# A change to a kernel

A Trainium2 kernel in raw Bass. Each change is traced through the code before it is run; then its result is given, and at the end why.

## The inputs

From the reference program:

~~~python
kernel_name = 'mk_audio_tower_d1_tok_audfeat1024_r4_37e0f7'
~~~

The reference program's inputs, by name, type and shape:

~~~text
x: float32 [32, 375, 256]
L0_tok_h0: float32 [8]
L0_attn_W_qkv: float32 [768, 256]
L0_ffn_w1: float32 [256, 1024]
L0_ffn_b1: float32 [1024]
L0_ffn_w2: float32 [1024, 256]
L0_ffn_b2: float32 [256]
~~~

## The kernel

This version passes the check below.

~~~python
from contextlib import ExitStack
import numpy as np
import concourse.bass as bass
from concourse import mybir
F32 = mybir.dt.float32
F32R = mybir.dt.float32r
I32 = mybir.dt.int32
ALU = mybir.AluOpType
ACT = mybir.ActivationFunctionType
AX = mybir.AxisListType
P = 128
TAPS = 8
BLOCKS, BLOCK, LANE = 4, 25, 32
PACK = BLOCKS * BLOCK
GROUP = 4
COLS = GROUP * PACK
QUANT = 256.0
SEG = 64
ROUND_Q = 1.5 * 2.0 ** 23 / QUANT
ONE_PART = 15.9
class Group:
    def __init__(self, pairs, rest):
        self.rest = rest
        self.par = rest % 2
        self.pairs = pairs
        self.n = 2 * pairs + rest
        self.half = pairs + rest // 2
    def __add__(self, d):
        return Group(self.pairs, self.rest + d)
def after(eng, sem, count):
    if not isinstance(count, int) or count > 0:
        eng.wait_ge(sem, count)
def audio_layer(nc, x, h0, w_qkv, w1, b1, w2, b2, out):
    B, N, D = x.shape
    NOUT = out.shape[1]
    FF = w1.shape[1]
    DC, FC = D // P, FF // P
    HALF = FC // 2
    NG = B // GROUP
    SCALE = float(D) ** -0.5
    EPS = 1e-5
    assert B == NG * GROUP and BLOCK * (BLOCKS - 1) < NOUT <= PACK and D == 2 * P
    n_mid = (N + TAPS - 1) // 2
    mid0 = [2 * BLOCK * j - (TAPS - 2) for j in range(BLOCKS)]
    in0 = [2 * m - (TAPS - 2) for m in mid0]
    MID = 2 * BLOCK + TAPS - 2
    x_rows = [112, 128, 128, 96]
    x_row = [0, in0[1], in0[2], N - x_rows[3]]
    variant = [0, 1, 1, 2]
    band_of = [0, 1, 3]
    band_at = [0, x_rows[0], x_rows[0] + x_rows[1]]
    SECOND = band_at[2] + x_rows[3]
    BAND = SECOND + LANE
    x_v = x.rearrange("(g b) n d -> g n b d", b=GROUP)
    out_v = out.rearrange("(g b) n d -> g n b d", b=GROUP)
    out_rows = [min(BLOCK, NOUT - BLOCK * j) for j in range(BLOCKS)]
    with ExitStack() as ctx:
        def sb(name, shape, dt=F32):
            return ctx.enter_context(nc.sbuf_tensor(name, shape, dt))
        def sem(name):
            return ctx.enter_context(nc.semaphore(name))
        ident = sb("ident", [P, P])
        taps = sb("taps", [MID, TAPS])
        lowpass = sb("lowpass", [P, 3, LANE])
        qk_h, qk_l = sb("qk_h", [P, DC, D], F32R), sb("qk_l", [P, DC, D], F32R)
        wv_h, wv_l = sb("wv_h", [P, DC, D], F32R), sb("wv_l", [P, DC, D], F32R)
        w1_h, w1_l = sb("w1_h", [P, DC, FF], F32R), sb("w1_l", [P, DC, FF], F32R)
        w2_h, w2_l = sb("w2_h", [P, FC, D], F32R), sb("w2_l", [P, FC, D], F32R)
        b1_s = sb("b1_s", [FC, P])
        b1_q = sb("b1_q", [P, FC])
        b2_s = sb("b2_s", [1, D])
        b2_h, b2_l = sb("b2_h", [1, D], F32R), sb("b2_l", [1, D], F32R)
        ones = sb("ones", [1, P], F32R)
        eps = sb("eps", [P, GROUP])
        minus_half = sb("minus_half", [P, GROUP])
        next_seg = sb("next_seg", [P, 1])
        round_q = sb("round_q", [P, 1])
        column = sb("column", [P, 1])
        bound = sb("bound", [1, 4])
        large = sb("large", [1, 1], I32)
        xs = sb("xs", [P, BLOCKS, GROUP, D])
        y = sb("y", [P, 2, GROUP, D])
        stats = sb("stats", [P, 2, GROUP, 6])
        moments = sb("moments", [P, 2, GROUP, 2])
        vareps = sb("vareps", [P, 2, GROUP])
        rstd = sb("rstd", [P, 2, GROUP])
        xn = sb("xn", [P, 2, GROUP, D])
        x1_h, x1_l = sb("x1_h", [P, DC, COLS], F32R), sb("x1_l", [P, DC, COLS], F32R)
        x2_h, x2_l = sb("x2_h", [P, DC, COLS], F32R), sb("x2_l", [P, DC, COLS], F32R)
        t_h, t_l = sb("t_h", [P, DC, GROUP * P], F32R), sb("t_l", [P, DC, GROUP * P], F32R)
        vs = sb("vs", [PACK, GROUP, D])
        top = sb("top", [P, GROUP])
        minus_top = sb("minus_top", [P, GROUP])
        probs = sb("probs", [P, GROUP, PACK])
        rowsum = sb("rowsum", [P, GROUP])
        rinv = sb("rinv", [P, GROUP])
        probs_t = sb("probs_t", [NOUT, GROUP, P])
        h1 = sb("h1", [P, 2, GROUP, D])
        kq = sb("kq", [P, 2, HALF, COLS], I32)
        seg = sb("seg", [P, 2, HALF, COLS], I32)
        g0 = sb("g0", [P, 2, HALF, COLS])
        g1 = sb("g1", [P, 2, HALF, COLS])
        gl_h, gl_l = sb("gl_h", [P, FC, GROUP * P], F32R), sb("gl_l", [P, FC, GROUP * P], F32R)
        rounded = sb("rounded", [P, GROUP, D])
        o = sb("o", [P, 2, GROUP, D])
        def raw(tile, chunks, n):
            return tile[:, :, :, :].bitcast(F32).rearrange("p q c n -> p (q c n)")[:, 0:chunks * n].rearrange(
                "p (c n) -> p c n", c=chunks)
        w1_raw, w1_sq, w2_raw, wqkv_raw = raw(g1, DC, FF), raw(kq, DC, FF), raw(g0, FC, D), raw(seg, 3 * DC, D)
        placed = raw(kq, TAPS, BAND)[0:MID, :, :]
        offset, bands = (y[0:MID, 1, :, :].rearrange("p b d -> p (b d)")[:, v * BAND:(v + 1) * BAND]
                         for v in range(2))
        b1_row = rounded[0:1, :, :].rearrange("p b d -> p (b d)")
        psA = ctx.enter_context(nc.psum_tensor("psA", [P, GROUP, D], F32))
        psB = ctx.enter_context(nc.psum_tensor("psB", [P, 2, 512], F32))
        psC = ctx.enter_context(nc.psum_tensor("psC", [P, 2, 512], F32))
        psH = ctx.enter_context(nc.psum_tensor("psH", [P, 2, 512], F32))
        tokens_B = psB[:, :, :].rearrange("p a (b d) -> p (a b) d", d=D)
        def packed(ap):
            return ap.rearrange("p c (k l) -> p (c k) l", l=LANE)[:, :, 0:BLOCK]
        cleared = sem("cleared"); consts = sem("consts"); small_in = sem("small_in"); h0_in = sem("h0_in")
        qkv_in = sem("qkv_in"); w1_in = sem("w1_in"); w2_in = sem("w2_in"); offsets_made = sem("offsets_made")
        taps_placed = sem("taps_placed"); bands_made = sem("bands_made"); lowpass_mm = sem("lowpass_mm")
        lowpass_made = sem("lowpass_made"); qk_mm = sem("qk_mm"); wv_mm = sem("wv_mm")
        qk_split = sem("qk_split"); wv_split = sem("wv_split"); w1_split = sem("w1_split"); b_made = sem("b_made")
        w2_split = sem("w2_split"); w1_squared = sem("w1_squared"); norms_mm = sem("norms_mm")
        bound_done = sem("bound_done"); large_ready = sem("large_ready")
        b1_mm = sem("b1_mm"); b1_made = sem("b1_made")
        x_in = sem("x_in"); conv_done = sem("conv_done"); y_ready = sem("y_ready")
        bn_done, moments_ready, vareps_done, rstd_ready, xn_ready, xt_done, xh_ready, xl_ready = (
            [sem(f"{what}_{n}") for n in (1, 2)] for what in (
                "bn_done", "moments_ready", "vareps_done", "rstd_ready", "xn_ready", "xt_done", "xh_ready", "xl_ready"))
        t_done = sem("t_done"); v_done = sem("v_done"); th_ready = sem("th_ready"); tl_ready = sem("tl_ready")
        v_ready = sem("v_ready"); s_done = sem("s_done"); top_done = sem("top_done"); mtop_ready = sem("mtop_ready")
        p_ready = sem("p_ready"); rinv_ready = sem("rinv_ready"); pt_done = sem("pt_done"); pt_ready = sem("pt_ready")
        pv_done = sem("pv_done"); h1_ready = sem("h1_ready")
        h_done = sem("h_done"); k_ready = sem("k_ready"); seg_ready = sem("seg_ready"); gelu_done = sem("gelu_done")
        rest_done = sem("rest_done"); part_done = sem("part_done"); slope_done = sem("slope_done"); line_done = sem("line_done")
        m_ready = sem("m_ready"); g_ready = sem("g_ready"); fo_done = sem("fo_done"); q_ready = sem("q_ready"); held = sem("held")
        fin_ready = sem("fin_ready"); o_free = [sem("o_free_0"), sem("o_free_1")]
        block = ctx.enter_context(nc.Block())
        def run(eng, iteration):
            def straight(i):
                iteration(Group(0, i), *(0 <= i + d < NG for d in (2, 1, 0, -1)))
            for i in (-2, -1, 0):
                straight(i)
            with eng.Fori(0, (NG - 3) // 2) as r:
                iteration(Group(r, 1), True, True, True, True)
                iteration(Group(r, 2), True, True, True, True)
            for i in range(1 + (NG - 3) // 2 * 2, NG + 1):
                straight(i)
        @block.sync
        def _(sp):
            def load(f):
                after(sp, conv_done, f.n)
                for j in range(BLOCKS):
                    sp.dma_start(xs[0:x_rows[j], j, :, :],
                                 x_v[f.n, x_row[j]:x_row[j] + x_rows[j], :, :]).then_inc(x_in, 16)
            def store(e):
                sp.wait_ge(fin_ready, 2 * e.n + 2)
                for j in range(BLOCKS):
                    sp.dma_start(out_v[e.n, BLOCK * j:BLOCK * j + out_rows[j], :, :],
                                 o[LANE * j:LANE * j + out_rows[j], e.par, :, :]).then_inc(o_free[e.par], 16)
            for par in range(2):
                sp.sem_inc(o_free[par], 1)
            sp.dma_start(taps[:, :], h0.partition_broadcast(MID)).then_inc(h0_in, 16)
            load(Group(0, 0))
            sp.dma_start(wqkv_raw, w_qkv.rearrange("(c p) d -> p c d", p=P)).then_inc(qkv_in, 16)
            sp.dma_start(b1_s[:, :], b1.rearrange("(c p) -> c p", p=P)).then_inc(small_in, 16)
            sp.dma_start(b1_row[:, :], b1.rearrange("(a f) -> a f", a=1)).then_inc(small_in, 16)
            sp.dma_start(b2_s[:, :], b2.rearrange("(a d) -> a d", a=1)).then_inc(small_in, 16)
            sp.dma_start(w1_raw, w1.rearrange("(c p) f -> p c f", p=P)).then_inc(w1_in, 16)
            sp.dma_start(w2_raw, w2.rearrange("(c p) d -> p c d", p=P)).then_inc(w2_in, 16)
            def iteration(k, loads, stores):
                if loads:
                    load(k + 3)
                if stores:
                    store(k + -1)
            for i in (-2, -1, 0):
                iteration(Group(0, i), True, False)
            with sp.Fori(0, (NG - 4) // 2) as r:
                iteration(Group(r, 1), True, True)
                iteration(Group(r, 2), True, True)
            for i in range(1 + (NG - 4) // 2 * 2, NG + 1):
                iteration(Group(0, i), i + 3 < NG, True)
            for par in range(2):
                sp.wait_ge(o_free[par], 16 * BLOCKS * (NG // 2) + 1)
        @block.gpsimd
        def _(pool):
            nc.gpsimd.memset(ident[:, :], 0.0).then_inc(cleared, 1)
            for v, j in enumerate(band_of):
                nc.gpsimd.iota(offset[:, band_at[v]:band_at[v] + x_rows[j]], [[1, x_rows[j]]],
                               base=x_row[j] - in0[j], channel_multiplier=-2,
                               allow_small_or_imprecise_dtypes=True)
            nc.gpsimd.iota(offset[:, SECOND:BAND], [[-2, LANE]], base=0, channel_multiplier=1,
                           allow_small_or_imprecise_dtypes=True).then_inc(cleared, 1)
            pool.wait_ge(cleared, 2)
            nc.gpsimd.affine_select(out=ident[:, :], in_=ident[:, :], compare_op=ALU.not_equal, fill=1.0,
                                    base=0, pattern=[[-1, P]], channel_multiplier=1).then_inc(consts, 1)
            nc.gpsimd.affine_select(out=offset[:, 0:x_rows[0]], in_=offset[:, 0:x_rows[0]],
                                    compare_op=ALU.is_ge, fill=-1.0, base=mid0[0],
                                    pattern=[[0, x_rows[0]]], channel_multiplier=1)
            nc.gpsimd.affine_select(out=offset[:, band_at[2]:SECOND], in_=offset[:, band_at[2]:SECOND],
                                    compare_op=ALU.is_ge, fill=-1.0, base=n_mid - 1 - mid0[3],
                                    pattern=[[0, x_rows[3]]], channel_multiplier=-1)
            nc.gpsimd.affine_select(out=offset[:, SECOND:BAND], in_=offset[:, SECOND:BAND],
                                    compare_op=ALU.is_ge, fill=-1.0, base=BLOCK - 1,
                                    pattern=[[-1, LANE]], channel_multiplier=0).then_inc(offsets_made, 1)
            nc.gpsimd.memset(eps[:, :], EPS)
            nc.gpsimd.memset(minus_half[:, :], -0.5).then_inc(consts, 1)
            pool.wait_ge(consts, 2)
            for tile in (t_h, t_l, gl_h, gl_l):
                last = nc.gpsimd.memset(tile[:, :, :].bitcast(F32), 0.0)
            last.then_inc(cleared, 1)
            def inverse_std(g, n):
                pool.wait_ge(moments_ready[n], g.n + 1)
                after(pool, xn_ready[n], g.n)
                nc.gpsimd.tensor_tensor(vareps[:, n, :], moments[:, n, :, 1], eps[:, :],
                                        ALU.add).then_inc(vareps_done[n], 1)
                pool.wait_ge(vareps_done[n], g.n + 1)
                nc.gpsimd.tensor_tensor(rstd[:, n, :], vareps[:, n, :], minus_half[:, :],
                                        ALU.pow).then_inc(rstd_ready[n], 1)
            def hold(f):
                pool.wait_ge(h1_ready, f.n + 1)
                pool.wait_ge(o_free[f.par], 16 * BLOCKS * f.half + 1)
                pool.nop(nofuse=True)
                nc.gpsimd.tensor_copy(o[:, f.par, :, :], h1[:, f.par, :, :]).then_inc(held, 1)
            def iteration(k, pre, attn, up, down):
                if pre:
                    inverse_std(k + 2, 0)
                if attn:
                    inverse_std(k + 1, 1)
                    hold(k + 1)
            run(pool, iteration)
        @block.scalar
        def _(act):
            def copy(dst, src, scale=1.0):
                return nc.scalar.activation(dst, src, ACT.Copy, scale=scale)
            act.wait_ge(lowpass_mm, 1)
            for v, j in enumerate(band_of):
                last = copy(lowpass[0:x_rows[j], v, :], psC[0:x_rows[j], 0, v * LANE:(v + 1) * LANE])
            last.then_inc(lowpass_made, 1)
            def weights():
                act.wait_ge(qk_mm, 1)
                copy(qk_h[:, :, :], psB[:, :, 0:D]).then_inc(qk_split, 1)
                act.wait_ge(wv_mm, 1)
                copy(wv_h[:, :, :], psH[:, 0, :].rearrange("p (c d) -> p c d", c=DC)).then_inc(wv_split, 1)
                act.wait_ge(b1_mm, 1)
                copy(b1_q[:, :], psH[:, 1, 0:FC], QUANT).then_inc(b1_made, 1)
            def ff_weights():
                act.wait_ge(w1_in, 16)
                nc.scalar.activation(w1_sq, w1_raw, ACT.Square).then_inc(w1_squared, 1)
                copy(w1_h[:, :, :], w1_raw).then_inc(w1_split, 1)
                act.wait_ge(w2_in, 16)
                copy(w2_h[:, :, :], w2_raw).then_inc(w2_split, 1)
                act.wait_ge(w1_split, 2)
                act.wait_ge(w2_split, 2)
                act.wait_ge(norms_mm, 1)
                act.wait_ge(b1_made, 1)
                act.wait_ge(cleared, 3)
                act.wait_ge(large_ready, 1)
                return act.value_load(large[0:1, 0:1], min_val=0, max_val=1)
            def copy_y(n):
                act.wait_ge(conv_done, n.n + 1)
                after(act, h1_ready, n.n - 1)
                copy(y[:, n.par, :, :], psA[:, :, :]).then_inc(y_ready, 1)
            def split_x(g, n, dst, src):
                act.wait_ge(xt_done[n], g.n + 1)
                if n == 0:
                    after(act, s_done, g.n)
                else:
                    after(act, h_done, FC * g.n)
                copy(dst[:, :, :].rearrange("p c (k l) -> p (c k) l", l=BLOCK), packed(src)).then_inc(xh_ready[n], 1)
            def split_t(f):
                act.wait_ge(t_done, f.n + 1)
                copy(t_h[:, :, :].rearrange("p c (k l) -> p c k l", l=LANE)[:, :, :, 0:BLOCK],
                     psC[:, :, 0:COLS].rearrange("p c (k l) -> p c k l", l=BLOCK)).then_inc(th_ready, 1)
            def copy_v(f):
                act.wait_ge(v_done, f.n + 1)
                after(act, pv_done, f.n)
                copy(vs[:, :, :], tokens_B[0:PACK, :, :]).then_inc(v_ready, 1)
            def softmax(f):
                act.wait_ge(mtop_ready, f.n + 1)
                after(act, pt_done, f.n)
                after(act, rinv_ready, f.n)
                for b in range(GROUP):
                    last = nc.scalar.activation(probs[:, b, 0:NOUT], psC[:, 0, b * P:b * P + NOUT], ACT.Exp,
                                                bias=minus_top[:, b:b + 1], scale=SCALE,
                                                accum_out=rowsum[:, b:b + 1])
                last.then_inc(p_ready, 1)
            def copy_p(f):
                act.wait_ge(pt_done, f.n + 1)
                after(act, pv_done, f.n)
                copy(probs_t[:, :, :], psC[0:NOUT, 1, :].rearrange("p (b n) -> p b n", b=GROUP)).then_inc(pt_ready, 1)
            def quantize(k, c):
                q = c // HALF
                act.wait_ge(h_done, FC * k.n + c + 1)
                if c % HALF == 0:
                    after(act, g_ready, 2 * k.n + q - 1)
                nc.scalar.activation(kq[:, q, c % HALF, :], psH[:, c % 2, 0:COLS], ACT.Identity,
                                     bias=b1_q[:, c:c + 1], scale=QUANT).then_inc(k_ready, 1)
            def gelu_starts(k, q):
                act.wait_ge(seg_ready, 2 * k.n + q + 1)
                nc.scalar.activation(g0[:, q, :, :], seg[:, q, :, :], ACT.Gelu, scale=1.0 / QUANT)
            def gelu_ends(k, q):
                nc.scalar.activation(g1[:, q, :, :], seg[:, q, :, :], ACT.Gelu, bias=next_seg[:, 0:1],
                                     scale=1.0 / QUANT).then_inc(gelu_done, 1)
            def unquantize(k, q, large_act):
                with act.If(large_act < 1):
                    act.wait_ge(m_ready, 2 * k.n + q + 1)
                    copy(gl_h[:, q * HALF:(q + 1) * HALF, :].rearrange("p c (k l) -> p (c k) l", l=LANE)[:, :, 0:BLOCK],
                         kq[:, q, :, :].rearrange("p c (k l) -> p (c k) l", l=BLOCK), 1.0 / QUANT).then_inc(g_ready, 1)
            def round_out(e, p):
                act.wait_ge(fo_done, GROUP * e.n + 2 * p + 2)
                nc.scalar.activation(rounded[:, 2 * p:2 * p + 2, :], tokens_B[:, 2 * p:2 * p + 2, :],
                                     ACT.Identity, bias=round_q[:, 0:1]).then_inc(q_ready, 1)
            large_act = [None]
            def iteration(k, pre, attn, up, down):
                n, f, e = k + 2, k + 1, k + -1
                first = k.n if isinstance(k.n, int) else None
                if attn:
                    split_t(f)
                    copy_v(f)
                if up:
                    quantize(k, 0)
                    quantize(k, 1)
                if attn:
                    softmax(f)
                if pre:
                    copy_y(n)
                if down:
                    unquantize(e, 1, large_act[0])
                if up:
                    quantize(k, 2)
                    quantize(k, 3)
                if attn:
                    copy_p(f)
                if up:
                    gelu_starts(k, 0)
                    gelu_ends(k, 0)
                if down:
                    round_out(e, 0)
                    round_out(e, 1)
                if up:
                    quantize(k, 4)
                    quantize(k, 5)
                if pre and first == -2:
                    weights()
                if pre:
                    split_x(n, 0, x1_h, psB[:, :, :])
                if up:
                    quantize(k, 6)
                    quantize(k, 7)
                    unquantize(k, 0, large_act[0])
                if attn:
                    split_x(f, 1, x2_h, psC[:, :, :])
                if up:
                    gelu_starts(k, 1)
                    gelu_ends(k, 1)
                if first == -1:
                    large_act[0] = ff_weights()
            run(act, iteration)
        @block.vector
        def _(dve):
            nc.vector.memset(ones[:, :].bitcast(F32), 1.0)
            nc.vector.memset(column[:, :], 1.0)
            nc.vector.memset(next_seg[:, :], SEG / QUANT)
            nc.vector.memset(round_q[:, :], ROUND_Q).then_inc(b_made, 1)
            dve.wait_ge(h0_in, 16)
            dve.wait_ge(offsets_made, 1)
            for s in range(TAPS):
                last = nc.vector.tensor_scalar(placed[:, s, :], offset[:, :], float(s), taps[:, s:s + 1],
                                               ALU.is_equal, ALU.mult)
            last.then_inc(taps_placed, 1)
            dve.wait_ge(taps_placed, 1)
            nc.vector.tensor_reduce(bands[:, :], placed[:, :, :].rearrange("p s n -> p n s"), AX.X,
                                    ALU.add).then_inc(bands_made, 1)
            def split_lo(lo, src, hi):
                return nc.vector.tensor_tensor(lo, src, hi, ALU.subtract)
            def weights():
                dve.wait_ge(qk_split, 1)
                split_lo(qk_l[:, :, :], psB[:, :, 0:D], qk_h[:, :, :].bitcast(F32)).then_inc(qk_split, 1)
                dve.wait_ge(wv_split, 1)
                split_lo(wv_l[:, :, :], psH[:, 0, :].rearrange("p (c d) -> p c d", c=DC),
                         wv_h[:, :, :].bitcast(F32)).then_inc(wv_split, 1)
            def ff_weights():
                dve.wait_ge(small_in, 48)
                nc.vector.tensor_copy(b2_h[:, :], b2_s[:, :]).then_inc(b_made, 1)
                dve.wait_ge(b_made, 2)
                split_lo(b2_l[:, :], b2_s[:, :], b2_h[:, :].bitcast(F32)).then_inc(b_made, 1)
                dve.wait_ge(w1_split, 1)
                split_lo(w1_l[:, :, :], w1_raw, w1_h[:, :, :].bitcast(F32)).then_inc(w1_split, 1)
                dve.wait_ge(w2_split, 1)
                split_lo(w2_l[:, :, :], w2_raw, w2_h[:, :, :].bitcast(F32)).then_inc(w2_split, 1)
                dve.wait_ge(norms_mm, 1)
                nc.vector.tensor_reduce(bound[:, 0:1], psH[0:1, :, :], AX.XY, ALU.max)
                nc.vector.tensor_reduce(bound[:, 1:2], b1_row, AX.X, ALU.max,
                                        apply_absolute_value=True).then_inc(bound_done, 1)
                dve.wait_ge(bound_done, 1)
                nc.vector.tensor_scalar(bound[:, 2:3], bound[:, 1:2], -1.0, ONE_PART, ALU.mult,
                                        ALU.add).then_inc(bound_done, 1)
                dve.wait_ge(bound_done, 2)
                nc.vector.tensor_scalar(bound[:, 3:4], bound[:, 2:3], 0.0, bound[:, 2:3], ALU.max,
                                        ALU.mult).then_inc(bound_done, 1)
                dve.wait_ge(bound_done, 3)
                nc.vector.tensor_scalar(large[:, :], bound[:, 0:1], float(D), bound[:, 3:4], ALU.mult,
                                        ALU.is_ge).then_inc(large_ready, 1)
                dve.wait_ge(large_ready, 1)
                dve.wait_ge(cleared, 3)
                return dve.value_load(large[0:1, 0:1], min_val=0, max_val=1)
            def layer_norm(g, n, src):
                after(dve, moments_ready[n], g.n)
                for b in range(GROUP):
                    last = nc.vector.bn_stats(stats[:, n, b, :], src[:, b, :])
                last.then_inc(bn_done[n], 1)
                dve.wait_ge(bn_done[n], g.n + 1)
                after(dve, xn_ready[n], g.n)
                dve.nop(nofuse=True)
                for b in range(GROUP):
                    last = nc.vector.bn_aggr(moments[:, n, b, :], stats[:, n, b, :])
                last.then_inc(moments_ready[n], 1)
            def normalize(g, n, src):
                dve.wait_ge(rstd_ready[n], g.n + 1)
                after(dve, xt_done[n], g.n)
                for b in range(GROUP):
                    last = nc.vector.tensor_scalar(xn[:, n, b, :], src[:, b, :], moments[:, n, b, 0:1],
                                                   rstd[:, n, b:b + 1], ALU.subtract, ALU.mult)
                last.then_inc(xn_ready[n], 1)
            def split_x(g, n, lo, src, hi):
                dve.wait_ge(xh_ready[n], g.n + 1)
                split_lo(lo[:, :, :].rearrange("p c (k l) -> p (c k) l", l=BLOCK), packed(src),
                         hi[:, :, :].bitcast(F32).rearrange("p c (k l) -> p (c k) l", l=BLOCK)).then_inc(xl_ready[n], 1)
            def split_t(f):
                dve.wait_ge(th_ready, f.n + 1)
                split_lo(t_l[:, :, :].rearrange("p c (k l) -> p c k l", l=LANE)[:, :, :, 0:BLOCK],
                         psC[:, :, 0:COLS].rearrange("p c (k l) -> p c k l", l=BLOCK),
                         t_h[:, :, :].bitcast(F32).rearrange("p c (k l) -> p c k l", l=LANE)[:, :, :, 0:BLOCK]
                         ).then_inc(tl_ready, 1)
            def row_tops(f):
                dve.wait_ge(s_done, f.n + 1)
                after(dve, mtop_ready, f.n)
                nc.vector.tensor_reduce(top[:, :], psC[:, 0, :].rearrange("p (b n) -> p b n", b=GROUP)[:, :, 0:NOUT],
                                        AX.X, ALU.max).then_inc(top_done, 1)
                dve.wait_ge(top_done, f.n + 1)
                after(dve, p_ready, f.n)
                nc.vector.tensor_scalar(minus_top[:, :], top[:, :], -SCALE, None, ALU.mult).then_inc(mtop_ready, 1)
            def inverse_sums(f):
                dve.wait_ge(p_ready, f.n + 1)
                after(dve, h1_ready, f.n)
                nc.vector.reciprocal(rinv[:, :], rowsum[:, :]).then_inc(rinv_ready, 1)
            def residual(f):
                dve.wait_ge(rinv_ready, f.n + 1)
                dve.wait_ge(pv_done, f.n + 1)
                after(dve, held, f.n - 1)
                for b in range(GROUP):
                    last = nc.vector.scalar_tensor_tensor(out=h1[:, f.par, b, :], in0=psA[:, b, :],
                                                          scalar=rinv[:, b:b + 1], in1=y[:, f.par, b, :],
                                                          op0=ALU.mult, op1=ALU.add)
                last.then_inc(h1_ready, 1)
            def segments(k, q):
                dve.wait_ge(k_ready, FC * k.n + (q + 1) * HALF)
                nc.vector.tensor_scalar(seg[:, q, :, :], kq[:, q, :, :], -SEG, None,
                                        ALU.bitwise_and).then_inc(seg_ready, 1)
                dve.wait_ge(seg_ready, 2 * k.n + q + 1)
                nc.vector.tensor_scalar(kq[:, q, :, :], kq[:, q, :, :], SEG - 1, None,
                                        ALU.bitwise_and).then_inc(rest_done, 1)
            def slopes(k, q):
                dve.wait_ge(gelu_done, 2 * k.n + q + 1)
                nc.vector.tensor_tensor(g1[:, q, :, :], g1[:, q, :, :], g0[:, q, :, :],
                                        ALU.subtract).then_inc(slope_done, 1)
            def rises(k, q):
                dve.wait_ge(rest_done, 2 * k.n + q + 1)
                dve.wait_ge(slope_done, 2 * k.n + q + 1)
                nc.vector.scalar_tensor_tensor(out=g1[:, q, :, :], in0=kq[:, q, :, :], scalar=QUANT / SEG,
                                               in1=g1[:, q, :, :], op0=ALU.mult, op1=ALU.mult).then_inc(line_done, 1)
            def lines(k, q):
                dve.wait_ge(line_done, 2 * k.n + q + 1)
                nc.vector.scalar_tensor_tensor(out=kq[:, q, :, :], in0=g0[:, q, :, :], scalar=QUANT,
                                               in1=g1[:, q, :, :], op0=ALU.mult, op1=ALU.add).then_inc(m_ready, 1)
            def two_parts(k, q, large_dve):
                def half(gl):
                    return gl[:, q * HALF:(q + 1) * HALF, :].rearrange("p c (k l) -> p (c k) l", l=LANE)[:, :, 0:BLOCK]
                quanta = kq[:, q, :, :].rearrange("p c (k l) -> p (c k) l", l=BLOCK)
                with dve.If(large_dve > 0):
                    dve.wait_ge(m_ready, 2 * k.n + q + 1)
                    nc.vector.tensor_scalar(half(gl_h), quanta, 1.0 / QUANT, None, ALU.mult).then_inc(part_done, 1)
                    dve.wait_ge(part_done, 2 * k.n + q + 1)
                    nc.vector.scalar_tensor_tensor(out=half(gl_l), in0=quanta, scalar=1.0 / QUANT,
                                                   in1=half(gl_h).bitcast(F32), op0=ALU.mult,
                                                   op1=ALU.subtract).then_inc(g_ready, 1)
            def finish(e, p):
                dve.wait_ge(q_ready, 2 * e.n + p + 1)
                dve.wait_ge(held, e.n + 1)
                two = slice(2 * p, 2 * p + 2)
                nc.vector.scalar_tensor_tensor(out=o[:, e.par, two, :], in0=rounded[:, two, :], scalar=-ROUND_Q,
                                               in1=o[:, e.par, two, :], op0=ALU.add,
                                               op1=ALU.add).then_inc(fin_ready, 1)
            large_dve = [None]
            def iteration(k, pre, attn, up, down):
                n, f, e = k + 2, k + 1, k + -1
                first = k.n if isinstance(k.n, int) else None
                if attn:
                    split_t(f)
                if down:
                    slopes(e, 1)
                    rises(e, 1)
                if attn:
                    row_tops(f)
                if down:
                    lines(e, 1)
                    two_parts(e, 1, large_dve[0])
                if pre:
                    dve.wait_ge(y_ready, n.n + 1)
                    layer_norm(n, 0, y[:, n.par, :, :])
                if up:
                    segments(k, 0)
                if pre:
                    normalize(n, 0, y[:, n.par, :, :])
                if attn:
                    inverse_sums(f)
                    residual(f)
                    dve.wait_ge(h1_ready, f.n + 1)
                    layer_norm(f, 1, h1[:, f.par, :, :])
                if up:
                    slopes(k, 0)
                if attn:
                    normalize(f, 1, h1[:, f.par, :, :])
                if up:
                    rises(k, 0)
                    lines(k, 0)
                    two_parts(k, 0, large_dve[0])
                if first == -2:
                    weights()
                if pre:
                    split_x(n, 0, x1_l, psB[:, :, :], x1_h)
                if up:
                    segments(k, 1)
                if attn:
                    split_x(f, 1, x2_l, psC[:, :, :], x2_h)
                if down:
                    finish(e, 0)
                    finish(e, 1)
                if first == -1:
                    large_dve[0] = ff_weights()
            run(dve, iteration)
        @block.tensor
        def _(pe):
            pe.wait_ge(bands_made, 1)
            for v, j in enumerate(band_of):
                last = nc.tensor.matmul(psC[0:x_rows[j], 0, v * LANE:(v + 1) * LANE],
                                        bands[:, band_at[v]:band_at[v] + x_rows[j]], bands[:, SECOND:BAND],
                                        start=True, stop=True)
            last.then_inc(lowpass_mm, 1)
            pe.wait_ge(lowpass_made, 1)
            def weights():
                pe.wait_ge(qkv_in, 16)
                pe.wait_ge(consts, 1)
                for d in range(DC):
                    for c in range(DC):
                        last = nc.tensor.matmul(psB[:, d, 0:D], wqkv_raw[:, c, d * P:(d + 1) * P],
                                                wqkv_raw[:, DC + c, :], start=(c == 0), stop=(c == DC - 1))
                last.then_inc(qk_mm, 1)
                for d in range(DC):
                    for c in range(DC):
                        last = nc.tensor.transpose(psH[:, 0, d * D + c * P:d * D + (c + 1) * P],
                                                   wqkv_raw[:, 2 * DC + c, d * P:(d + 1) * P], ident[:, :])
                last.then_inc(wv_mm, 1)
                pe.wait_ge(small_in, 48)
                nc.tensor.transpose(psH[:, 1, 0:FC], b1_s[:, :], ident[0:FC, 0:FC]).then_inc(b1_mm, 1)
            def column_norms():
                pe.wait_ge(w1_squared, 1)
                pe.wait_ge(wv_split, 2)
                pe.wait_ge(b1_made, 1)
                for n in range(2):
                    for c in range(DC):
                        last = nc.tensor.matmul(psH[0:1, n, :], column[:, :], w1_sq[:, c, n * 512:(n + 1) * 512],
                                                start=(c == 0), stop=(c == DC - 1))
                last.then_inc(norms_mm, 1)
            def three_pass(dst, lhs, rhs):
                terms = [(c, a, b) for c in range(DC) for a, b in ((0, 0), (0, 1), (1, 0))]
                for n, (c, a, b) in enumerate(terms):
                    last = nc.tensor.matmul(dst, lhs(a, c), rhs(b, c), start=(n == 0), stop=(n == len(terms) - 1))
                return last
            x1, x2, t = (x1_h, x1_l), (x2_h, x2_l), (t_h, t_l)
            qk, wv, w1s = (qk_h, qk_l), (wv_h, wv_l), (w1_h, w1_l)
            def low_pass(n):
                pe.wait_ge(x_in, 16 * BLOCKS * (n.n + 1))
                after(pe, h1_ready, n.n - 1)
                for b in range(0, GROUP, 2):
                    for j in range(BLOCKS):
                        K = x_rows[j]
                        last = nc.tensor.matmul(psA[LANE * j:LANE * (j + 1), b:b + 2, :],
                                                lowpass[0:K, variant[j], :], xs[0:K, j, b:b + 2, :],
                                                start=True, stop=True)
                last.then_inc(conv_done, 1)
            def transposes(g, n, dst):
                pe.wait_ge(xn_ready[n], g.n + 1)
                for b in range(GROUP):
                    for d in range(DC):
                        last = nc.tensor.transpose(dst[:, d, b * P:(b + 1) * P], xn[:, n, b, d * P:(d + 1) * P],
                                                   ident[:, :])
                last.then_inc(xt_done[n], 1)
            def values(f):
                pe.wait_ge(xl_ready[0], f.n + 1)
                for b in range(GROUP):
                    last = three_pass(tokens_B[0:PACK, b, :], lambda a, c: x1[a][:, c, b * PACK:(b + 1) * PACK],
                                      lambda a, c: wv[a][:, c, :])
                last.then_inc(v_done, 1)
            def queries(f):
                after(pe, xl_ready[1], f.n)
                for d in range(DC):
                    last = three_pass(psC[:, d, 0:COLS], lambda a, c: qk[a][:, c, d * P:(d + 1) * P],
                                      lambda a, c: x1[a][:, c, :])
                last.then_inc(t_done, 1)
            def scores(f):
                pe.wait_ge(tl_ready, f.n + 1)
                for b in range(GROUP):
                    last = three_pass(psC[:, 0, b * P:b * P + PACK], lambda a, c: t[a][:, c, b * P:(b + 1) * P],
                                      lambda a, c: x1[a][:, c, b * PACK:(b + 1) * PACK])
                last.then_inc(s_done, 1)
            def transpose_p(f):
                pe.wait_ge(p_ready, f.n + 1)
                for b in range(GROUP):
                    last = nc.tensor.transpose(psC[0:NOUT, 1, b * P:(b + 1) * P], probs[:, b, 0:NOUT], ident[:, :])
                last.then_inc(pt_done, 1)
            def attend(f, y_read):
                pe.wait_ge(pt_ready, f.n + 1)
                pe.wait_ge(v_ready, f.n + 1)
                pe.wait_ge(y_ready, y_read)
                for b in range(GROUP):
                    last = nc.tensor.matmul(psA[:, b, :], probs_t[:, b, :], vs[0:NOUT, b, :], start=True, stop=True)
                last.then_inc(pv_done, 1)
            def up_chunk(k, c):
                if c == 0:
                    pe.wait_ge(xl_ready[1], k.n + 1)
                after(pe, k_ready, FC * k.n + c - 1)
                three_pass(psH[:, c % 2, 0:COLS], lambda a, d: w1s[a][:, d, c * P:(c + 1) * P],
                           lambda a, d: x2[a][:, d, :]).then_inc(h_done, 1)
            def down_seq(e, b, v_read, large_pe):
                if b == 0:
                    pe.wait_ge(g_ready, 2 * e.n + 2)
                    if v_read is not None:
                        pe.wait_ge(v_ready, v_read)
                    else:
                        after(pe, q_ready, 2 * e.n)
                dst = tokens_B[:, b, :]
                for c in range(FC):
                    for w in (w2_h, w2_l):
                        nc.tensor.matmul(dst, gl_h[:, c, b * P:(b + 1) * P], w[:, c, :],
                                         start=(c == 0 and w is w2_h), stop=False)
                with pe.If(large_pe > 0):
                    for c in range(FC):
                        nc.tensor.matmul(dst, gl_l[:, c, b * P:(b + 1) * P], w2_h[:, c, :], start=False, stop=False)
                nc.tensor.matmul(dst, ones[:, :], b2_h[:, :], start=False, stop=False)
                nc.tensor.matmul(dst, ones[:, :], b2_l[:, :], start=False, stop=True).then_inc(fo_done, 1)
            large_pe = [None]
            def iteration(k, pre, attn, up, down):
                n, f, e = k + 2, k + 1, k + -1
                v_read = f.n + 1 if attn else None
                first = k.n if isinstance(k.n, int) else None
                if attn:
                    if first == -1:
                        pe.wait_ge(qk_split, 2)
                        pe.wait_ge(wv_split, 2)
                        pe.wait_ge(cleared, 3)
                    values(f)
                    queries(f)
                if up:
                    if first == 0:
                        pe.wait_ge(w1_split, 2)
                        pe.wait_ge(w2_split, 2)
                        pe.wait_ge(b_made, 3)
                        pe.wait_ge(large_ready, 1)
                        large_pe[0] = pe.value_load(large[0:1, 0:1], min_val=0, max_val=1)
                    up_chunk(k, 0)
                    up_chunk(k, 1)
                if attn:
                    scores(f)
                if pre:
                    low_pass(n)
                if up:
                    up_chunk(k, 2)
                    up_chunk(k, 3)
                if attn:
                    transpose_p(f)
                if down:
                    down_seq(e, 0, v_read, large_pe[0])
                if attn:
                    attend(f, n.n + 1 if pre else f.n + 1)
                if down:
                    for b in range(1, GROUP):
                        down_seq(e, b, v_read, large_pe[0])
                if up:
                    up_chunk(k, 4)
                    up_chunk(k, 5)
                if first == -2:
                    weights()
                    pe.wait_ge(qk_split, 2)
                if pre:
                    after(pe, v_ready, f.n + 1 if attn else 0)
                    after(pe, q_ready, 2 * (e.n + 1) if down else 0)
                    transposes(n, 0, psB)
                if up:
                    up_chunk(k, 6)
                    up_chunk(k, 7)
                if attn:
                    transposes(f, 1, psC)
                if first == -1:
                    column_norms()
            run(pe, iteration)
_INS = ["x", "L0_tok_h0", "L0_attn_W_qkv", "L0_ffn_w1", "L0_ffn_b1", "L0_ffn_w2", "L0_ffn_b2"]
_OUT = (32, 99, 256)
def kernel(**inputs):
    import numpy as _np
    import concourse.bacc as _bacc
    from concourse import mybir as _mybir
    from concourse.bass_utils import run_bass_kernel_spmd as _run
    nc = _bacc.Bacc("TRN2", target_bir_lowering=False, num_devices=1)
    arrays, args = {}, []
    for name in _INS:
        a = _np.ascontiguousarray(inputs[name])
        arrays[f"in_{name}"] = a
        args.append(nc.dram_tensor(f"in_{name}", a.shape, _mybir.dt.from_np(a.dtype), kind="ExternalInput").ap())
    args.append(nc.dram_tensor("out_0", _OUT, _mybir.dt.float32, kind="ExternalOutput").ap())
    audio_layer(nc, *args)
    r = _run(nc, [arrays], core_ids=[0])
    return r.results[0]["out_0"]
~~~

## The check

Each version is built for the chip and then run in the instruction-level simulator with its race detector on. The run must end, and the outputs must be finite and agree with the reference within bounds. A version can fail by a data race, a semaphore race, a deadlock, NaN or inf, wrong values, a read of memory that it has not written, or a refusal by the build. The simulator fills memory that was never written with NaN and refuses most reads of bytes that still belong to an earlier tile.

## Change 1, to the kernel above

~~~diff
--- before.py
+++ after.py
@@ -75,7 +75,7 @@
         minus_half = sb("minus_half", [P, GROUP])
         next_seg = sb("next_seg", [P, 1])
         round_q = sb("round_q", [P, 1])
-        column = sb("column", [P, 1])
+        column = sb("column", [P, 2], F32R)
         bound = sb("bound", [1, 4])
         large = sb("large", [1, 1], I32)
         xs = sb("xs", [P, BLOCKS, GROUP, D])
@@ -106,7 +106,8 @@
         def raw(tile, chunks, n):
             return tile[:, :, :, :].bitcast(F32).rearrange("p q c n -> p (q c n)")[:, 0:chunks * n].rearrange(
                 "p (c n) -> p c n", c=chunks)
-        w1_raw, w1_sq, w2_raw, wqkv_raw = raw(g1, DC, FF), raw(kq, DC, FF), raw(g0, FC, D), raw(seg, 3 * DC, D)
+        w1_sq = gl_l[:, 0:DC * FF // (GROUP * P), :].rearrange("p c n -> p (c n)").rearrange("p (c n) -> p c n", c=DC)
+        w1_raw, w2_raw, wqkv_raw = raw(g1, DC, FF), raw(g0, FC, D), raw(seg, 3 * DC, D)
         placed = raw(kq, TAPS, BAND)[0:MID, :, :]
         offset, bands = (y[0:MID, 1, :, :].rearrange("p b d -> p (b d)")[:, v * BAND:(v + 1) * BAND]
                          for v in range(2))
@@ -249,10 +250,12 @@
                 copy(b1_q[:, :], psH[:, 1, 0:FC], QUANT).then_inc(b1_made, 1)
             def ff_weights():
                 act.wait_ge(w1_in, 16)
+                act.wait_ge(cleared, 3)
                 nc.scalar.activation(w1_sq, w1_raw, ACT.Square).then_inc(w1_squared, 1)
                 copy(w1_h[:, :, :], w1_raw).then_inc(w1_split, 1)
                 act.wait_ge(w2_in, 16)
                 copy(w2_h[:, :, :], w2_raw).then_inc(w2_split, 1)
+            def activation_size():
                 act.wait_ge(w1_split, 2)
                 act.wait_ge(w2_split, 2)
                 act.wait_ge(norms_mm, 1)
@@ -344,8 +347,9 @@
                 if up:
                     quantize(k, 4)
                     quantize(k, 5)
-                if pre and first == -2:
+                if first == -2:
                     weights()
+                    ff_weights()
                 if pre:
                     split_x(n, 0, x1_h, psB[:, :, :])
                 if up:
@@ -358,12 +362,12 @@
                     gelu_starts(k, 1)
                     gelu_ends(k, 1)
                 if first == -1:
-                    large_act[0] = ff_weights()
+                    large_act[0] = activation_size()
             run(act, iteration)
         @block.vector
         def _(dve):
             nc.vector.memset(ones[:, :].bitcast(F32), 1.0)
-            nc.vector.memset(column[:, :], 1.0)
+            nc.vector.memset(column[:, :].bitcast(F32), 1.0)
             nc.vector.memset(next_seg[:, :], SEG / QUANT)
             nc.vector.memset(round_q[:, :], ROUND_Q).then_inc(b_made, 1)
             dve.wait_ge(h0_in, 16)
@@ -392,6 +396,7 @@
                 split_lo(w1_l[:, :, :], w1_raw, w1_h[:, :, :].bitcast(F32)).then_inc(w1_split, 1)
                 dve.wait_ge(w2_split, 1)
                 split_lo(w2_l[:, :, :], w2_raw, w2_h[:, :, :].bitcast(F32)).then_inc(w2_split, 1)
+            def size_up():
                 dve.wait_ge(norms_mm, 1)
                 nc.vector.tensor_reduce(bound[:, 0:1], psH[0:1, :, :], AX.XY, ALU.max)
                 nc.vector.tensor_reduce(bound[:, 1:2], b1_row, AX.X, ALU.max,
@@ -405,6 +410,7 @@
                 dve.wait_ge(bound_done, 3)
                 nc.vector.tensor_scalar(large[:, :], bound[:, 0:1], float(D), bound[:, 3:4], ALU.mult,
                                         ALU.is_ge).then_inc(large_ready, 1)
+            def activation_size():
                 dve.wait_ge(large_ready, 1)
                 dve.wait_ge(cleared, 3)
                 return dve.value_load(large[0:1, 0:1], min_val=0, max_val=1)
@@ -501,6 +507,8 @@
                 first = k.n if isinstance(k.n, int) else None
                 if attn:
                     split_t(f)
+                if first == -1:
+                    size_up()
                 if down:
                     slopes(e, 1)
                     rises(e, 1)
@@ -514,13 +522,15 @@
                     layer_norm(n, 0, y[:, n.par, :, :])
                 if up:
                     segments(k, 0)
-                if pre:
+                if pre and first != -1:
                     normalize(n, 0, y[:, n.par, :, :])
                 if attn:
                     inverse_sums(f)
                     residual(f)
                     dve.wait_ge(h1_ready, f.n + 1)
                     layer_norm(f, 1, h1[:, f.par, :, :])
+                if first == -1:
+                    normalize(n, 0, y[:, n.par, :, :])
                 if up:
                     slopes(k, 0)
                 if attn:
@@ -540,8 +550,10 @@
                 if down:
                     finish(e, 0)
                     finish(e, 1)
+                if first == -2:
+                    ff_weights()
                 if first == -1:
-                    large_dve[0] = ff_weights()
+                    large_dve[0] = activation_size()
             run(dve, iteration)
         @block.tensor
         def _(pe):
@@ -569,11 +581,11 @@
                 nc.tensor.transpose(psH[:, 1, 0:FC], b1_s[:, :], ident[0:FC, 0:FC]).then_inc(b1_mm, 1)
             def column_norms():
                 pe.wait_ge(w1_squared, 1)
+                pe.wait_ge(b1_made, 1)
                 pe.wait_ge(wv_split, 2)
-                pe.wait_ge(b1_made, 1)
                 for n in range(2):
                     for c in range(DC):
-                        last = nc.tensor.matmul(psH[0:1, n, :], column[:, :], w1_sq[:, c, n * 512:(n + 1) * 512],
+                        last = nc.tensor.matmul(psH[0:2, n, :], column[:, :], w1_sq[:, c, n * 512:(n + 1) * 512],
                                                 start=(c == 0), stop=(c == DC - 1))
                 last.then_inc(norms_mm, 1)
             def three_pass(dst, lhs, rhs):
@@ -663,8 +675,13 @@
                         pe.wait_ge(qk_split, 2)
                         pe.wait_ge(wv_split, 2)
                         pe.wait_ge(cleared, 3)
-                    values(f)
-                    queries(f)
+                    if first == -1:
+                        queries(f)
+                        values(f)
+                        column_norms()
+                    else:
+                        values(f)
+                        queries(f)
                 if up:
                     if first == 0:
                         pe.wait_ge(w1_split, 2)
@@ -690,6 +707,8 @@
                 if down:
                     for b in range(1, GROUP):
                         down_seq(e, b, v_read, large_pe[0])
+                if attn and not pre:
+                    transposes(f, 1, psC)
                 if up:
                     up_chunk(k, 4)
                     up_chunk(k, 5)
@@ -703,10 +722,8 @@
                 if up:
                     up_chunk(k, 6)
                     up_chunk(k, 7)
-                if attn:
+                if attn and pre:
                     transposes(f, 1, psC)
-                if first == -1:
-                    column_norms()
             run(pe, iteration)
 _INS = ["x", "L0_tok_h0", "L0_attn_W_qkv", "L0_ffn_w1", "L0_ffn_b1", "L0_ffn_w2", "L0_ffn_b2"]
 _OUT = (32, 99, 256)
~~~

### Trace

**Step 1. The hunks in order.**
- `column` becomes [P, 2] F32R.
- `w1_sq` moves from `kq` to `gl_l[:, 0:4, :]`, seen as [P, 2, 1024]. `w1_raw`, `w2_raw`, `wqkv_raw` stay.
- ACT: `ff_weights` gains `wait_ge(cleared, 3)` and is cut in two. The first part runs at k = -2, before `split_x(n, 0, ...)`. The rest is `activation_size` at k = -1.
- DVE: `column` is memset through a bitcast. `ff_weights` is cut into three: the splits at the end of k = -2, `size_up` after `split_t(0)` at k = -1, `activation_size` at the end of k = -1. At k = -1 `normalize(n, 0)` moves behind `layer_norm(f, 1)`.
- PE: two waits are swapped; the norms go to `psH[0:2, n, :]`. At k = -1 the order is `queries`, `values`, `column_norms`; elsewhere `values`, `queries`. `transposes(f, 1, psC)` moves earlier where attn holds and pre does not.

**Step 2. Shapes of the new operands.** FF = 1024, DC = 2, FC = 8, GROUP*P = 512. `DC * FF // 512` = 4, so the slice holds 4*512 = 2048 columns, split as 2 x 1024. The moving slice is 512 wide and the output is one 2 KiB bank. Stationary [128, 2] gives 2 output partitions, matching `psH[0:2, n, :]`. Both operands are now F32R. Squaring writes F32R from ACT. `column` is filled with 1.0 through `bitcast(F32)`, as `ones` is. The bound still reads only `psH[0:1, :, :]`, which is written. Growth is 4 bytes per partition.

**Step 3. Does `gl_l` still serve afterwards?** Pool zeroes it before `last.then_inc(cleared, 1)`, the third increment, and ACT now waits `cleared` >= 3 before the Square, so the memset cannot wipe the squares. The padding lanes 25..31 of chunks 0..3 keep squares. In `down_seq`, `gl_l` is stationary, so a padding column only makes a padding output row, and `store` takes `out_rows` = 25, 25, 25, 24 rows from each 32. These values stay finite and are not stored. `two_parts` overwrites the real lanes only after DVE has passed `norms_mm`, so after the norms matmuls read them.

**Step 4. Can ACT stall at k = -2?** It needs `w1_in` 16 and `w2_in` 16. SP issues both DMAs before its first `iteration`, where `conv_done` is first waited on. `cleared` 3 needs only Pool's preamble. DVE reaches its `ff_weights` after `split_x(0)`, which needs `xh_ready[0]` = 1, given by ACT after its own `ff_weights`. ACT's part waits on no DVE split of w1 or w2. No cycle here.

**Step 5. PE at k = -2, then k = -1.** At k = -2, n = 0: `low_pass(0)`, `weights()`, `pe.wait_ge(qk_split, 2)`, `transposes(0, 0, psB)` with `xt_done[0]` = 1. Next comes k = -1, f = 0. The waits are `qk_split` 2, `wv_split` 2, `cleared` 3. Then `queries(0)` runs first. Its only wait is `after(pe, xl_ready[1], f.n)`, and with f.n = 0 `after` emits nothing.

What does `queries(0)` read? `qk` as `lhs` and `x1[a][:, c, :]` as `rhs`, that is `x1_h` and `x1_l`. The wait that covers those is `pe.wait_ge(xl_ready[0], f.n + 1)`, and it stands at the head of `values(f)`. In the old order `values` came first and sheltered `queries`. Now `values(0)` comes after `queries(0)`.

**Step 6. Does another wait cover x1 by chance?** The writers are ACT's `split_x(0, 0, x1_h, ...)`, incrementing `xh_ready[0]`, and DVE's `split_x`, incrementing `xl_ready[0]`.
- `qk_split` and `wv_split` reach 2 in DVE's `weights()`, which DVE runs before its `split_x(n, 0, x1_l, ...)`. They say nothing about x1.
- ACT's increments to the same semaphores come from its `weights()`, also before `split_x`.
- `cleared` comes from Pool's preamble.
- ACT's `split_x` itself waits `xt_done[0]` >= 1, from the transposes just before `queries(0)` in PE's stream. It can therefore start only around the time the queries may run, and nothing orders it against them.

So PE's read of `x1_h` and `x1_l` is unordered with the ACT and DVE writes. The new ACT order widens the gap: two weight waits, a Square over 2048 columns and two weight copies may precede `split_x(0, 0)`. The matmuls would probably read bytes never yet written. The later write of `x1_h` is also unordered with the PE read, so the conflict exists on every schedule.

**Step 7. PSUM and the remaining PE order.** `column_norms` writes both psH banks after `wv_split` 2 and `b1_made` 1, which end the earlier readers of bank 0 and bank 1. `size_up` reads after `norms_mm`; `up_chunk(0, 0)` comes after `pe.wait_ge(large_ready, 1)`. Both are ordered. `queries(0)` writes psC, whose earlier reader, ACT's copy of the lowpass, ended at `lowpass_made`. `values(0)` writes psB after `xl_ready[0]` = 1, hence after the split read it.

**Step 8. DVE at k = -1.** `split_t(0)`, then `size_up` waits `norms_mm`, which PE gives after `values(0)`; no DVE result is missing for it beyond `wv_split` and `xl_ready[0]`, both from k = -2. `residual(0)` needs `pv_done` 1; PE's `attend(0, 2)` needs `y_ready` 2, given by ACT's `copy_y(1)`, which does not need the delayed `normalize(1, 0)`. PE's `transposes(1, 0)` follows `attend`, so the delay makes no cycle.

**Step 9. The moved tail transposes.** With NG = 8, attn without pre holds at k = 6, f = 7. `transposes(7, 1, psC)` needs `xn_ready[1]` = 8, after `slopes(6, 0)`, which needs only chunks 0..3 of `up_chunk`. `attend` has waited `pt_ready`, so `psC` bank 1 has been read, and bank 0 was read by the softmax before `p_ready`. This closes.

**Step 10. Weighing.** One fault is left and is certain: at k = -1, `queries(0)` reads `x1_h` and `x1_l` without `xl_ready[0]`. It can surface as a data race or as an unwritten read. The conflict itself is two unordered accesses to the same SBUF bytes, which the race detector should report whatever the timing. The forecast is a data race.

Verdict before the run: it fails with a data race (chance of passing: 3 in 100).

### Result

The version read memory that it had not written, or went out of bounds.

~~~text
RuntimeError: Attempt to read data for sbuf tensor x1_h (id: 37) accessed memory that's uninitialized
~~~

## Trying a fix

Steps 5 and 6 found this fault: the message's uninitialized `x1_h` is the moving operand of `queries(0)`, issued at k = -1 before the `xl_ready[0]` wait in `values(0)`. The repair must supply that wait ahead of `queries(f)`, covering `x1_l` too.

~~~diff
--- before.py
+++ after.py
@@ -677,4 +677,5 @@
                         pe.wait_ge(cleared, 3)
                     if first == -1:
+                        pe.wait_ge(xl_ready[0], f.n + 1)
                         queries(f)
                         values(f)
~~~

DVE's increment of `xl_ready[0]` follows its wait on `xh_ready[0]`, so both x1 halves are written before `queries(0)`. Neither write needs a PE result later than `transposes(0, 0, psB)`, so the wait adds no cycle, and the second increment follows `transposes(1, 0, psB)`. Other iterations keep `values` first. What remains is a hidden fault in the moved squares, the two-row F32R norms or the tail transposes; their orderings recount clean, so a pass is likely. Chance of passing: 90 in 100.

The patched version passed the check.

The run confirms that the early read of `x1_h` is gone and that no hidden fault stops the check; the patched version was not run on a chip. The added wait cures the fault and takes back no part of the change. `values(0)` repeats the same wait, which is then already met. The moved squares, the two-row norms and the tail transposes passed only together; no run tested them alone.

## Why change 1 failed

The deciding rule is the Trainium skill's architecture overview: engines run in parallel and meet only through semaphores. Before the change, `values(f)` ran first on PE, and the wait at its head also covered the reads in `queries(f)`. The guarded wait inside `queries` emits nothing for f.n = 0. A chip could be harmed too, since group 0's queries could use stale bytes (not run).

The trace in hindsight. Steps 5 and 6 reached the cause. Step 10 named an unwritten read among the outcomes but ranked the data race first: "the race detector should report whatever the timing". It assumed that the pair would be reported before the read itself was refused.

The printed code favours the read. The first write of `x1_h` stands in ACT's stream behind `weights()` and `ff_weights()`, with a Square and a weight copy of 2048 columns each and a third copy of `w2_raw`. By the Trainium skill's ScalarE timing, 186 ns + 0.833 ns per element, each takes about 1.9 µs. Part of that work may overlap PE's wait before its `transposes`, but the write must in any case wait for `xt_done[0]`, while `queries(0)` follows the same transposes in PE's stream. DVE's first write of `x1_l` comes later still. So the early read of unwritten bytes was very likely.

The trace named no second fault, and the patched version passed with the rest of the change in place.

To carry over. When two calls on one engine are swapped, list the waits inside the callee that used to run first and check what the other callee reads or writes under them, above all in the first trip, where a guarded wait emits nothing. If the buffer's first write sits behind new long work on its engine, forecast the unwritten read ahead of the race.
